# A change to a kernel

A Trainium2 kernel in Tile for eight cores. Each change is traced through the code before it is run; then its result is given, and at the end why.

## The inputs

From the reference program:

~~~python
kernel_name = 'mk_flamingo_gated_d1_seqx_r4_69a3da'
~~~

The reference program's inputs, by name, type and shape, before any split over the cores:

~~~text
x: bfloat16 [8, 256, 1024]
ctx_4096: bfloat16 [8, 256, 1024]
g_xattn: bfloat16 [1]
g_ffn: bfloat16 [1]
L0_xattn_Wt: bfloat16 [256, 256]
L0_xattn_Wp: bfloat16 [256, 256]
L0_xattn_Wg: bfloat16 [256, 256]
L0_xattn_Wz: bfloat16 [256, 32]
L0_xattn_gn_w: bfloat16 [256]
L0_xattn_gn_b: bfloat16 [256]
L0_ffn_A_w: bfloat16 [512, 1024]
L0_ffn_B_w: bfloat16 [1024, 512]
L0_ffn_Wq_w: bfloat16 [16, 1024]
L0_ffn_keys: bfloat16 [64, 16]
~~~

## The kernel

This version passes the check below. Parts that the changes do not touch are left out, as marked.

~~~python
import concourse.bass as bass
from concourse import mybir
from concourse.libnrt import PhysicalAddress, get_dma_mask_from_physical, logical_to_physical_core_id
FP32 = mybir.dt.float32
BF16 = mybir.dt.bfloat16
ACT = mybir.ActivationFunctionType
ALU = mybir.AluOpType
ET = mybir.EngineType
# ... lines 9 to 34 stand in the diff
        "x": (AX, None, None),
        "ctx_4096": (AX, None, None),
        "L0_ffn_A_w": (AX, None),
        "L0_ffn_B_w": (AX, None),
    }
def kernel(tc, ins, outs):
    nc = tc.nc
    out = outs[0]
    x_d = ins["x"][0]
    c_d = ins["ctx_4096"][0]
    v, s, g, te = nc.vector, nc.scalar, nc.gpsimd, nc.tensor
    HS = [slice(0, H), slice(H, D)]
    with tc.sbuf_pool(name="cst", bufs=1) as cp, tc.psum_pool(name="pa", bufs=7) as pa, tc.psum_pool(
        name="pw", bufs=1
    ) as pw:
        def ps(name, dt=FP32):
            return pa.tile([P, 512 if dt == FP32 else 1024], dt, name=name, tag="a")
        def sb(name, shape, dt=FP32):
            return cp.tile(shape, dt, name=name)
        def flat(t):
            return t.rearrange("p a b -> p (a b)")
        x_s = sb("x_s", [P, 2, D], BF16)
        c_s = sb("c_s", [P, 2, D], BF16)
        wt_n = sb("wt_n", [P, 2, C], BF16)
        wz_n = sb("wz_n", [P, 2, 32], BF16)
        wp_n = sb("wp_n", [P, 2, C], BF16)
        wg_n = sb("wg_n", [P, 2, C], BF16)
        a_n = sb("a_n", [80, D], BF16)
        amn = sb("amn", [80, 1])
        amb = sb("amb", [80, P], BF16)
        b_n = sb("b_n", [P, N], BF16)
# ... lines 66 to 73 stand in the diff
        wu = sb("wu", [P, H], BF16)
        ident = sb("ident", [P, P], BF16)
        identf = sb("identf", [P, P])
        grp = sb("grp", [P, P])
        dum = sb("dum", [P, 2])
# ... lines 79 to 94 stand in the diff
            g.memset(identf[:], 0.0)
            g.affine_select(out=identf[:], in_=identf[:], compare_op=ALU.not_equal, fill=1.0, base=0,
                            pattern=[[-1, P]], channel_multiplier=1)
            g.tensor_copy(out=ident[:], in_=identf[:])
            with nc.allow_non_contiguous_dma(reason="tiny"):
                g.dma_start(out=gts[:, 0:1], in_=ins["g_xattn"][:].partition_broadcast(P))
# ... lines 101 to 106 stand in the diff
            v.memset(keys_n[:, 0:64], 0.0)
            v.memset(grp[:], 0.0)
            for i in range(4):
                v.memset(grp[32 * i : 32 * i + 32, 32 * i : 32 * i + 32], 1.0 / 32.0)
            v.memset(cT[:, :, C : C + 1], 0.25)
            tiles = {}
            ops = {}
            def op(f):
                ops[f.__name__] = f
                return f
            def ev(name, dst, src):
                (s.copy if name in ON_ACT else v.tensor_copy)(out=dst, in_=src)
            def rpow(dst, src):
                g.tensor_tensor(out=dst, in0=src, in1=mhalf[:, 0 : dst.shape[1]], op=ALU.pow)
            def new(name, dt=FP32):
                tiles[name] = ps(name, dt)
                return tiles[name]
            def transp(name, n, src, rows=P, width=P):
                pt = new(name, BF16)
                for j in range(n):
                    te.transpose(pt[:, j * width : j * width + width], src(j), ident[0:width, 0:width])
                return pt
            def oct(pt):
                return pt[:].rearrange("p (a b) -> p a b", a=8)
            warm_t = pw.tile([P, H], FP32, name="warm_t", tag="w")
            def fill(n):
                for i in range(n):
                    te.matmul(warm_t[:], lhsT=wu[:, 0:P], rhs=wu[:], start=True, stop=True)
            def small(name, shape, dt=FP32):
                if name not in tiles:
                    tiles[name] = sb(name, shape, dt)
                return tiles[name]
            x1 = sb("x1", [P, 2, D], BF16)
# ... lines 140 to 155 stand in the diff
            def wzt():
                transp("wzt", 2, lambda j: wzb[:, j, :])
            @op
            def wzte():
                s.activation(out=flat(wzT[:]), in_=tiles["wzt"][:, 0:256], func=ACT.Copy, scale=32.0)
            @op
            def wc():
                pt = new("wc")
                for ct in range(2):
                    for ot in range(2):
                        te.matmul(pt[:, ct * C + ot * P : ct * C + ot * P + P],
                                  lhsT=wt_n[:, ot, ct * P : ct * P + P], rhs=wzT[:, ot, :], start=True, stop=True)
            @op
            def wce():
                ev("wce", flat(wcT_[:]), tiles["wc"][:])
            @op
            def wpp():
                transp("wpp", 4, lambda j: wp_n[:, j % 2, (j // 2) * P : (j // 2) * P + P])
            @op
            def wpTe():
                ev("wpTe", flat(wpT_[:]), tiles["wpp"][:, 0:512])
            @op
            def asum():
                if "asum" in ON_ACT:
                    s.activation(out=flat(x1[:])[0:80, 0:D], in_=a_n[:], func=ACT.Copy, scale=1.0 / D, accum_out=amn[:])
                else:
                    v.tensor_scalar(out=flat(x1[:])[0:80, 0:D], in0=a_n[:], scalar1=1.0 / D, scalar2=0.0, op0=ALU.mult,
                                    op1=ALU.add, accum_out=amn[:])
            @op
            def ac():
                v.tensor_scalar(out=amb[:], in0=wu[0:80, 0:P], scalar1=amn[:], scalar2=None, op0=ALU.subtract)
            @op
            def aS():
                pt = new("aS")
                for j in range(8):
                    te.matmul(pt[:, j * 64 : j * 64 + 64], lhsT=a_n[0:64, j * P : j * P + P], rhs=ident[0:64, 0:64],
                              start=True, stop=False)
                    te.matmul(pt[:, j * 64 : j * 64 + 64], lhsT=amb[0:64, :], rhs=ident[0:64, 0:64], start=False,
# ... lines 194 to 200 stand in the diff
                te.transpose(pt[0:80, 0:E], keys_n[:], ident[0:E, 0:E])
            @op
# ... lines 203 to 247 stand in the diff
                cc.wait_inc(cc.sems[-2], 16, acquire=[a_r[:]])
            @op
            def bS():
                transp("bS", 4, lambda j: b_n[:, j * P : j * P + P])
            @op
            def bSe():
                ev("bSe", flat(b_m[:]), tiles["bS"][:, 0:512])
            @op
            def bc3():
                cc.remote_dma_broadcast_einops(b_r[:].rearrange("p r a b -> p r (a b)"), flat(b_m[:]),
                                               remote_sem=cc.sems[-1], repeat="R p f -> S p R f")
                cc.wait_inc(cc.sems[-1], 16, acquire=[b_r[:]])
            def wcT(ct, t):
                return wcT_[:, ct, t * P : t * P + P]
            def wpT(ct, t):
                return wpT_[:, ct, t * P : t * P + P]
            wgT = sb("wgT", [P, 2, C], BF16)
            @op
            def wgp():
                transp("wgp", 4, lambda j: wg_n[:, j % 2, (j // 2) * P : (j // 2) * P + P])
            @op
            def wgTe():
                ev("wgTe", flat(wgT[:]), tiles["wgp"][:, 0:512])
            tg = sb("tg", [P, 2])
# ... lines 272 to 275 left out
            rx = sb("rx", [P, 2])
# ... lines 277 to 281 left out
            def tgop():
                s.activation(out=tg[:], in_=gts[:], func=ACT.Tanh)
            @op
            def S():
                pt = new("S")
                for t in range(2):
                    for dt in range(8):
                        te.matmul(pt[:, t : t + 1], lhsT=cT[:, dt, t * P : t * P + P], rhs=cT[:, dt, C : C + 1],
                                  start=(dt == 0), stop=(dt == 7))
            @op
            def Sse():
                v.tensor_scalar(out=cmn[:], in0=tiles["S"][:, 0:2], scalar1=4.0 / D, scalar2=None, op0=ALU.mult)
                v.tensor_copy(out=Ss[:], in_=tiles["S"][:, 0:2])
            @op
            def SSg():
                g.tensor_copy(out=SS[:, :, 0], in_=Ss[:])
                g.tensor_tensor(out=SS[:, :, 1], in0=Ss[:], in1=SS[:, :, 0], op=ALU.subtract)
            @op
# ... lines 300 to 313 stand in the diff
            @op
            def summ():
                pt = new("G")
                for k in range(2):
                    for t in range(2):
                        for ct in range(2):
                            te.matmul(pt[:, 4 * k + 2 * t : 4 * k + 2 * t + 2],
                                      lhsT=wcT(ct, t) if k else wgT[:, ct, t * P : t * P + P],
                                      rhs=SS[:, ct, :], start=(ct == 0), stop=(ct == 1))
            @op
            def suma():
                v.tensor_copy(out=flat(Gs[:]), in_=tiles["G"][:, 0:8])
            @op
            def sumb():
                v.tensor_tensor(out=G1[:], in0=Gs[:, :, 0], in1=Gs[:, :, 1], op=ALU.add)
            @op
            def sumc():
                v.tensor_scalar(out=ust[:, :, 0], in0=G1[:, 2:4], scalar1=4.0 / D, scalar2=None, op0=ALU.mult)
            at = sb("at", [P, 2])
            na = sb("na", [P, 2])
            junk = sb("junk", [P, C], BF16)
            gwh = sb("gwh", [P, 2])
            rc0 = sb("rc0", [P, 2])
            dmu = sb("dmu", [P, 2])
            sc = sb("sc", [P, 2])
            ck = sb("ck", [P, 2])
            @op
            def gates():
# ... lines 342 to 344 left out
            def gates2():
                v.tensor_scalar(out=rc0[:], in0=gnwb[:, 1, :], scalar1=tg[:, 0:1], scalar2=None, op0=ALU.mult)
                v.tensor_scalar(out=tf[:], in0=tg[:, 1:2], scalar1=2.0, scalar2=None, op0=ALU.mult)
            sq = sb("sq", [P, D], BF16)
            var = sb("var", [P, 2, 2])
            vsum = sb("vsum", [P, 2])
            r2 = sb("r2", [P, 2])
            def per_tile(t):
                tsl = slice(t * P, t * P + P)
                T = str(t)
                x1T = sb("x1T" + T, [P, 8, P], BF16)
                zg = sb("zg" + T, [P, N], BF16)
                zT = sb("zT" + T, [P, 4, P], BF16)
                y = sb("y" + T, [P, D], BF16)
                tiles["y" + T] = y
# ... lines 360 to 366 stand in the diff
                rs = sb("rs" + T, [P, 1])
                m8 = sb("m8" + T, [P, 16])
# ... lines 369 to 374 stand in the diff
                def o(name):
                    def deco(fn):
                        ops[name] = fn
                        return fn
                    return deco
                @o("xTp" + T)
                def _():
                    transp("xTp" + T, 8, lambda j: x_s[:, t, j * P : j * P + P])
                @o("cTp" + T)
                def _():
                    transp("cTp" + T, 8, lambda j: c_s[:, t, j * P : j * P + P])
                def half_ops(h):
                    k = T + str(h)
                    d4 = slice(4 * h, 4 * h + 4)
                    def quad(pt):
                        return pt[:, HS[h]].rearrange("p (a b) -> p a b", a=4)
                    @o("xT" + k + "e")
                    def _():
                        ev("xT" + k + "e", xT[:, d4, tsl], quad(tiles["xTp" + T]))
                    @o("cT" + k + "e")
                    def _():
                        ev("cT" + k + "e", cT[:, d4, tsl], quad(tiles["cTp" + T]))
                    @o("M" + k)
                    def _():
                        pt = new("M" + T) if h == 0 else tiles["M" + T]
                        for dt in range(4 * h, 4 * h + 4):
                            te.matmul(pt[:, 0 : C + 1], lhsT=xT[:, dt, tsl], rhs=cT[:, dt, :], start=(dt == 0),
                                      stop=(dt == 7))
# ... lines 403 to 405 left out
                def _():
                    for h in range(2):
                        v.bn_stats(out=xbn[:, t, 6 * h : 6 * h + 6], in_=x_s[:, t, HS[h]])
                @o("ag" + T)
                def _():
                    v.bn_aggr(out=xmv[:, t, :], in_=xbn[:, t, :])
                    v.tensor_scalar(out=xve[:, t : t + 1], in0=xmv[:, t, 1:2], scalar1=1e-5, scalar2=None,
                                    op0=ALU.add)
                @o("rx" + T)
                def _():
                    rpow(rx[:, t : t + 1], xve[:, t : t + 1])
                def h_ops(h):
                    @o("hc" + T + str(h))
                    def _():
                        hch, ch, xh = hc[:, t, HS[h]], c_s[:, t, HS[h]], x_s[:, t, HS[h]]
                        if "hc" + T + str(h) in ON_POOL:
                            g.tensor_tensor(out=hch, in0=ch, in1=tg[:, 0:1].to_broadcast([P, H]), op=ALU.mult)
                            g.tensor_tensor(out=hch, in0=hch, in1=xh, op=ALU.add)
                        else:
                            v.scalar_tensor_tensor(out=hch, in0=ch, scalar=tg[:, 0:1], in1=xh, op0=ALU.mult,
                                                   op1=ALU.add)
                h_ops(0)
                h_ops(1)
                @o("mh" + T)
                def _():
                    src = tiles["M" + T][:, 0 : C + 1]
                    if "mh" + T in ON_ACT:
                        s.activation(out=mh[:, t, :], in_=src, func=ACT.Identity, scale=rx[:, t : t + 1])
                    else:
                        v.tensor_scalar(out=mh[:, t, :], in0=src, scalar1=rx[:, t : t + 1], scalar2=None,
                                        op0=ALU.mult)
                def u_ops(h):
                    k = T + str(h)
                    @o("u" + k)
                    def _():
                        pt = new("u" + k)
                        for ct in range(2):
                            te.matmul(pt[:], lhsT=wcT(ct, t), rhs=c_s[:, ct, HS[h]], start=(ct == 0), stop=(ct == 1))
                    @o("usq" + k)
# ... lines 445 to 502 stand in the diff
                                           op0=ALU.mult, op1=ALU.mult, accum_out=at[:, t : t + 1])
                @o("na" + T)
                def _():
                    v.scalar_tensor_tensor(out=na[:, t : t + 1], in0=tiles["T1" + T][:, C : C + 1],
                                           scalar=G1[:, t : t + 1], in1=at[:, t : t + 1], op0=ALU.mult,
                                           op1=ALU.subtract)
                @o("gu" + T)
                def _():
                    pt = new("gp" + T)
                    te.matmul(pt[:, 0:3], lhsT=grp[:], rhs=ust[:, t, :], start=True, stop=True)
                @o("gva" + T)
                def _():
                    v.tensor_scalar(out=gjk[:], in0=tiles["gp" + T][:, 1:3], scalar1=1.0, scalar2=0.0, op0=ALU.mult,
                                    op1=ALU.add, accum_out=gus[:, 1:2])
                @o("gvb" + T)
                def _():
                    v.tensor_copy(out=gus[:, 0:1], in_=tiles["gp" + T][:, 0:1])
                @o("gvc" + T)
                def _():
                    v.scalar_tensor_tensor(out=gvr[:], in0=gus[:, 0:1], scalar=gus[:, 0:1], in1=gus[:, 1:2],
                                           op0=ALU.mult, op1=ALU.subtract)
                @o("gvd" + T)
                def _():
# ... lines 526 to 534 stand in the diff
                @o("sab" + T)
                def _():
                    v.tensor_tensor(out=aw[:], in0=ga_(), in1=gwh[:, t : t + 1], op=ALU.mult)
                @o("sac" + T)
                def _():
                    v.tensor_scalar(out=av[:], in0=av[:], scalar1=ga_(), scalar2=1e-5, op0=ALU.mult, op1=ALU.add)
                @o("rs" + T)
                def _():
                    rpow(rs[:], av[:])
                @o("sb" + T)
                def _():
                    v.tensor_tensor(out=sc[:, t : t + 1], in0=aw[:], in1=rs[:], op=ALU.mult)
                @o("rwa" + T)
                def _():
                    v.tensor_scalar(out=dmu[:, t : t + 1], in0=gus[:, 0:1], scalar1=sc[:, t : t + 1], scalar2=-1.0,
                                    op0=ALU.mult, op1=ALU.mult)
# ... lines 551 to 609 stand in the diff
                @o("vs" + T)
                def _():
                    v.scalar_tensor_tensor(out=vst, in0=var[:, t, 0:1], scalar=1e-5, in1=var[:, t, 1:2], op0=ALU.add,
                                           op1=ALU.add)
                @o("r2" + T)
                def _():
# ... lines 616 to 625 stand in the diff
                    v.max(out=m8[:, 8:16], in_=s1[:])
# ... lines 627 to 642 stand in the diff
                @o("f" + T)
                def _():
                    v.tensor_tensor(out=f[:], in0=f[:], in1=rt[:], op=ALU.mult)
                def g_ops(h):
                    k = T + str(h)
                    zsl, esl = slice(h * C, h * C + C), slice(h * 32, h * 32 + 32)
                    @o("zg" + k)
                    def _():
# ... lines 651 to 665 stand in the diff
                            pt = tiles["o" + k] if k == "00" or j else new("o" + k)
                            for nt in range(2 * j, 2 * j + 2):
                                te.matmul(pt[:], lhsT=zT[:, nt, :], rhs=b_r[:, 4 * h : 4 * h + 4, nt, :],
                                          start=(k != "00" and nt == 0), stop=(nt == 3))
                    o_part(0)
                    o_part(1)
                    if k == "00":
                        @o("res" + k)
                        def _():
                            te.matmul(new("o" + k)[:], lhsT=ident[:], rhs=x1[:, t, HS[h]], start=True, stop=False)
                    else:
                        @o("y" + k)
                        def _():
                            v.scalar_tensor_tensor(out=y[:, HS[h]], in0=tiles["o" + k][:], scalar=ck[:, t : t + 1],
                                                   in1=x1[:, t, HS[h]], op0=ALU.add, op1=ALU.add)
                    def y_part(j):
                        name = "y" + k + str(j)
                        cols = slice(h * H + j * C, h * H + j * C + C)
                        src = slice(j * C, j * C + C)
                        @o(name)
                        def _():
                            if name in ON_ACT:
                                s.activation(out=y[:, cols], in_=tiles["o" + k][:, src], func=ACT.Identity,
                                             bias=ck[:, t : t + 1])
                            else:
                                v.tensor_scalar(out=y[:, cols], in0=tiles["o" + k][:, src],
                                                scalar1=ck[:, t : t + 1], scalar2=None, op0=ALU.add)
                    if k == "00":
                        y_part(0)
                        y_part(1)
                g_ops(0)
                g_ops(1)
            per_tile(0)
# ... lines 699 to 706 stand in the diff
                    root = PhysicalAddress.from_phys(
# ... lines 708 to 728 stand in the diff
~~~

## The check

Each version is built for the chip and then run in the instruction-level simulator with its race detector on. The run must end, and the outputs must be finite and agree with the reference within bounds. A version can fail by a data race, a semaphore race, a deadlock, NaN or inf, wrong values, a read of memory that it has not written, or a refusal by the build. The simulator fills memory that was never written with NaN and refuses most reads of bytes that still belong to an earlier tile. Tile gives a tile its slot at its first write; tiles of one tag take their slots in the order in which the code first writes them, while other ready work may be reordered; a deadlock over slots is found when the kernel is built.

## Change 1, to the kernel above

~~~diff
--- before.py
+++ after.py
@@ -9,26 +9,24 @@
 P = 128
 C, D, N, E, R = 256, 1024, 512, 64, 8
 H = 512
-CHUNKS = [(0, 0, 512), (0, 512, 1024), (1, 0, 512), (1, 512, 1024)]
 AX = ("core_a", "core_b", "hbm")
 ORDER = """
-fill.5 bn0 xTp0 xTp1 xT01e bn1 xT00e cTp0 xT10e ag0 cTp1 cT00e wzbg xT11e cT10e fill.1 wpp ag1 rx0 cT01e M10
-cT11e tgop rx1 wpTe kt wzt S kte hc01 wzte wgp asum M00 Sse gates wc wgTe SSg M11 gates2 wce hc10 hc00 M01 mh1
-u01 hh0 mh0 ac summ u00 uh01 usq01 T10 uh00 hmg usq00 suma sumb RR sumc at0 gu0 RRe na0 aS gvb0 gva0 gvc0 ga0
-aSe gvd0 crx coh0 coa0 saa0 cod0 sab0 sac0 coc0 bc2 coe0 cob0 rs0 cof0 u10 cRe xRe hc11 sb0 She u11 usq10 x101
-T11 vsa0 x103 usq11 vsb0 x100 x102 Su gu1 at1 Sue xq00 vsc0 bS gvb1 na1 xq00e r20 gva1 xq03 spx0 ga1 gvc1 bSe
-mx0 gvd1 xq01 mr0 xq02 saa1 z00 xq01e my0 bc3 sac1 xq02e ms0 sab1 rs1 rt0 z01 xq03e mk0 sm0 z02 ex0 sb1 x110
-res00 rc0 bma1 z030 f0 x111 xq10 z031 zg00 xq10e xq11 zg01 xq11e zq00 z10 rwa0 bmb1 zq00e x112 var10 zq01 x113
-o000 zq01e spx1 var11 xq12 mx1 o001 mr1 rwb0 xq12e o010 vs1 y001 y000 r21 xq13 my1 o011 ms1 xq13e g0 mk1 rwa1
-z11 sm1 y01 ex1 z12 rc1 rt1 g1 z130 f1 rwb1 z131 zg10 zg11 fill.1 zq10 zq10e zq11 zq11e o100 o101 o110 y10
-o111 g2 y11 g3
+fill.5 wzbg wzt wzte cTp0 cTp1 cT00e tgop cT01e bn0 xTp0 cT10e wc cT11e hc00 xTp1 xT01e xT00e bn1 wgp xT10e S
+M00 xT11e Sse wpp wce ag0 M10 SSg wgTe wpTe rx0 M01 ag1 hc11 asum summ rx1 M11 suma hc01 mh0 u00 mh1 ml0 u01
+usq00 ml1 T1h0 sumb ac usq01 kt sumc T1l0 aS kte at0 gates2 gu0 na0 qk aSe T1h1 gvb0 gva0 qke ga0 gvc0 T1l1
+bc2 gvd0 gates bS saa0 u11 sac0 sab0 bSe at1 rs0 u10 usq11 hmg sb0 na1 x100 usq10 hc10 x101 fill.2 gu1 xq00
+gva1 gvb1 xq00e0 bma0 xq01 gvc1 xq00e1 bmb0 ga1 gvd1 var01 xq01e1 xq01e0 bc3 saa1 fill.1 sp00 sac1 sp01 var00
+rwa0 z000 sab1 rs1 mx0 rwb0 mr0 z010 sm0 my0 vs0 sb1 ms0 z001 r20 x110 res00 x111 ex0 xq10 z011 ge0 xq10e0 rt0
+xq10e1 rc0 xq11 bma1 f0 bmb1 zg00 z100 xq11e1 xq11e0 zg01 zq00 var11 sp10 sp11 zq00e zq01 var10 o000 zq01e mx1
+rwa1 mr1 o001 sm1 vs1 o010 r21 y001 y000 o011 my1 g0 ex1 ms1 z110 ge1 rt1 y01 z101 z111 rc1 g1 f1 zg10 zg11
+fill.1 zq10 rwb1 zq10e zq11 zq11e o100 o101 o110 y10 o111 g2 y11 g3
 """.split()
 ON_ACT = set("""
-RRe Sue aSe asum bSe cRe cT00e cT01e mh1 wce wpTe xT00e xT01e xT10e xT11e xq00e xq01e xq02e xq03e xq10e xq11e
-xq12e xq13e y000 zq00e zq11e
+aSe asum bSe cT01e cT10e cT11e kte mh1 wce wpTe xT00e xT10e xT11e xq00e0 xq00e1 xq10e0 xq10e1 xq11e0 xq11e1
+y001 zq11e
 """.split())
 ON_POOL = set("""
-hc10 hc11
+hc00 hc01 hc10
 """.split())
 def input_shard_spec():
     return {
@@ -66,8 +64,9 @@
         gnwb = sb("gnwb", [P, 2, 2], BF16)
         gts = sb("gts", [P, 2], BF16)
         keys_n = sb("keys_n", [E, 80], BF16)
-        a_m = sb("a_m", [P, 512], BF16)
-        a_r = sb("a_r", [P, 8, 512], BF16)
+        a_m = sb("a_m", [P, 576], BF16)
+        a_r = sb("a_r", [P, 8, 576], BF16)
+        wq_n = sb("wq_n", [80, P], BF16)
         b_m = sb("b_m", [P, 4, P], BF16)
         b_r = sb("b_r", [P, 8, 4, P], BF16)
         recv = sb("recv", [P, 8, 2, D], BF16)
@@ -79,16 +78,20 @@
         mhalf = sb("mhalf", [P, 2])
         xT = sb("xT", [P, 8, C], BF16)
         cT = sb("cT", [P, 8, C + 1], BF16)
-        with tc.collective(replica_groups=[list(range(8))], shared_outs=[a_r[:], b_r[:], recv[:]], sems=4 * len(CHUNKS) + 2) as cc, tc.manual_schedule():
+        with tc.collective(replica_groups=[list(range(8))], shared_outs=[a_r[:], b_r[:], recv[:]], sems=18) as cc, tc.manual_schedule():
             dma = nc.sync.dma_start
-            for t in range(2):
-                dma(out=x_s[:, t, :], in_=x_d[t * P : (t + 1) * P, :])
-            for t in range(2):
-                dma(out=c_s[:, t, :], in_=c_d[t * P : (t + 1) * P, :])
-            for dst, nm in ((wz_n, "Wz"), (wt_n, "Wt"), (wp_n, "Wp"), (wg_n, "Wg")):
+            def load(dst, nm):
                 dma(out=dst[:], in_=ins["L0_xattn_" + nm][:].rearrange("(t p) c -> p t c", p=P))
+            load(wz_n, "Wz")
+            load(wt_n, "Wt")
+            for dst, src in ((c_s, c_d), (x_s, x_d)):
+                for t in range(2):
+                    dma(out=dst[:, t, :], in_=src[t * P : (t + 1) * P, :])
+            load(wp_n, "Wp")
+            load(wg_n, "Wg")
             dma(out=a_n[0:64, :], in_=ins["L0_ffn_A_w"][:])
             dma(out=b_n[:], in_=ins["L0_ffn_B_w"][:])
+            pid = g.partition_id()
             v.memset(wu[:], 0.0)
             v.memset(dum[:], 0.0)
             s.activation(out=dum[:], in_=dum[:], func=ACT.Exp)
@@ -101,6 +104,7 @@
                 g.dma_start(out=gts[:, 1:2], in_=ins["g_ffn"][:].partition_broadcast(P))
                 g.dma_start(out=keys_n[:, 64:80], in_=ins["L0_ffn_keys"][:])
                 g.dma_start(out=a_n[64:80, :], in_=ins["L0_ffn_Wq_w"][:])
+                g.dma_start(out=wq_n[64:80, :], in_=ins["L0_ffn_Wq_w"][:, bass.ds(pid * P, P)])
                 g.dma_start(out=gnwb[:, 0, :], in_=ins["L0_xattn_gn_w"][:].rearrange("(t p) -> p t", p=P))
                 g.dma_start(out=gnwb[:, 1, :], in_=ins["L0_xattn_gn_b"][:].rearrange("(t p) -> p t", p=P))
             v.memset(mhalf[:], -0.5)
@@ -140,16 +144,12 @@
             wzb = sb("wzb", [P, 2, P], BF16)
             wzT = sb("wzT", [P, 2, P], BF16)
             wcT_ = sb("wcT_", [P, 2, C], BF16)
-            wpT_ = sb("wpT_", [P, 2, C])
+            wpT_ = sb("wpT_", [P, 2, C], BF16)
             keysT = sb("keysT", [80, E], BF16)
-            wR = sb("wR", [P, 8, E], BF16)
-            cRs = sb("cRs", [P, 2, E], BF16)
-            Sh = sb("Sh", [P, 2, E])
-            Sus = sb("Sus", [P, 2, E])
             @op
             def wzbg():
                 for ot in range(2):
-                    g.tensor_tensor(out=wzb[:, ot, :].rearrange("p (a b) -> p a b", a=4),
+                    v.tensor_tensor(out=wzb[:, ot, :].rearrange("p (a b) -> p a b", a=4),
                                     in0=grp[:].rearrange("p (a b) -> p a b", a=4),
                                     in1=wz_n[:, ot, :].unsqueeze(1).to_broadcast([P, 4, 32]), op=ALU.mult)
             @op
@@ -194,7 +194,7 @@
                               stop=True)
             @op
             def aSe():
-                ev("aSe", a_m[:], tiles["aS"][:, 0:512])
+                ev("aSe", a_m[:, 0:512], tiles["aS"][:, 0:512])
             @op
             def kt():
                 pt = new("kt", BF16)
@@ -203,45 +203,13 @@
             def kte():
                 ev("kte", keysT[64:80, :], tiles["kt"][64:80, 0:E])
             @op
-            def RR():
-                pt = new("RR")
-                for dt in range(8):
-                    te.matmul(pt[:, dt * E : dt * E + E], lhsT=a_n[64:80, dt * P : dt * P + P], rhs=keysT[64:80, :],
-                              start=True, stop=False)
-                    te.matmul(pt[:, dt * E : dt * E + E], lhsT=amb[64:80, :], rhs=keysT[64:80, :], start=False,
-                              stop=True)
-            @op
-            def RRe():
-                ev("RRe", flat(wR[:]), tiles["RR"][:])
-            @op
-            def crx():
-                pt = new("cx")
-                for k, src in enumerate((cT, xT)):
-                    for t in range(2):
-                        o_ = (2 * k + t) * E
-                        for dt in range(8):
-                            te.matmul(pt[:, o_ : o_ + E], lhsT=src[:, dt, t * P : t * P + P], rhs=wR[:, dt, :],
-                                      start=(dt == 0), stop=(dt == 7))
-            @op
-            def cRe():
-                ev("cRe", flat(cRs[:]), tiles["cx"][:, 0 : 2 * E])
-            @op
-            def xRe():
-                v.tensor_copy(out=flat(Sh[:]), in_=tiles["cx"][:, 2 * E : 4 * E])
-            @op
-            def She():
-                v.scalar_tensor_tensor(out=flat(Sh[:]), in0=tiles["cx"][:, 0 : 2 * E], scalar=tg[:, 0:1],
-                                       in1=flat(Sh[:]), op0=ALU.mult, op1=ALU.add)
-            @op
-            def Su():
-                pt = new("Su")
-                for t in range(2):
-                    for ct in range(2):
-                        te.matmul(pt[:, t * E : t * E + E], lhsT=wcT(ct, t), rhs=cRs[:, ct, :], start=(ct == 0),
-                                  stop=(ct == 1))
-            @op
-            def Sue():
-                ev("Sue", flat(Sus[:]), tiles["Su"][:, 0 : 2 * E])
+            def qk():
+                pt = new("qk")
+                te.matmul(pt[:, 0:E], lhsT=wq_n[64:80, :], rhs=keysT[64:80, :], start=True, stop=False)
+                te.matmul(pt[:, 0:E], lhsT=amb[64:80, :], rhs=keysT[64:80, :], start=False, stop=True)
+            @op
+            def qke():
+                ev("qke", a_m[:, 512:576], tiles["qk"][:, 0:E])
             @op
             def bc2():
                 cc.remote_dma_broadcast_einops(a_r[:], a_m[:], remote_sem=cc.sems[-2], repeat="R p f -> S p R f")
@@ -300,14 +268,11 @@
             def hmg():
                 g.tensor_scalar(out=hm[:], in0=cmn[:], scalar1=tg[:, 0:1], scalar2=None, op0=ALU.mult)
                 g.tensor_tensor(out=hm[:], in0=hm[:], in1=xmv[:, :, 0], op=ALU.add)
-            mh = sb("mh", [P, 2, C + 1])
+            mh = sb("mh", [P, 2, C + 1], BF16)
+            ml = sb("ml", [P, 2, C + 1], BF16)
             hc = sb("hc", [P, 2, D], BF16)
             ujk = sb("ujk", [P, H], BF16)
-            ujk2 = sb("ujk2", [P, H], BF16)
             ust = sb("ust", [P, 2, 3])
-            uh = sb("uh", [P, 2])
-            hh = sb("hh", [P, 1])
-            co = sb("co", [P, 4])
             nb = sb("nb", [P, 2])
             Gs = sb("Gs", [P, 4, 2])
             G1 = sb("G1", [P, 4])
@@ -360,7 +325,6 @@
                 gus = sb("gus" + T, [P, 2])
                 gvr = sb("gvr" + T, [P, 1])
                 gjk = sb("gjk" + T, [P, 2])
-                sp = sb("sp" + T, [P, E])
                 rt = sb("rt" + T, [P, 1])
                 av = sb("av" + T, [P, 1])
                 aw = sb("aw" + T, [P, 1])
@@ -369,6 +333,7 @@
                 s1 = sb("s1" + T, [P, E])
                 s2 = sb("s2" + T, [P, E])
                 ex = sb("ex" + T, [P, E])
+                sm = sb("sm" + T, [P, E])
                 ge = sb("ge" + T, [P, E])
                 ss = sb("ss" + T, [P, 1])
                 f = sb("f" + T, [P, 1])
@@ -445,58 +410,56 @@
                     def _():
                         s.activation(out=ujk[:], in_=tiles["u" + k][:], func=ACT.Square, scale=1.0 / 32.0,
                                      accum_out=ust[:, t, 1 + h : 2 + h])
-                    @o("uh" + k)
-                    def _():
-                        v.scalar_tensor_tensor(out=ujk2[:], in0=tiles["u" + k][:], scalar=2.0 / D,
-                                               in1=hc[:, t, HS[h]], op0=ALU.mult, op1=ALU.mult,
-                                               accum_out=uh[:, h : h + 1])
-                def q_ops(q):
-                    k = T + str(q)
-                    h = q // 2
-                    cols = slice(q * C, q * C + C)
-                    d2 = (2 * q, 2 * q + 1)
                     @o("x1" + k)
                     def _():
-                        v.scalar_tensor_tensor(out=x1[:, t, cols],
-                                               in0=tiles["u" + T + str(h)][:, (q % 2) * C : (q % 2) * C + C],
-                                               scalar=sc[:, t : t + 1], in1=hc[:, t, cols], op0=ALU.mult,
-                                               op1=ALU.add)
+                        v.scalar_tensor_tensor(out=x1[:, t, HS[h]], in0=tiles["u" + k][:], scalar=sc[:, t : t + 1],
+                                               in1=hc[:, t, HS[h]], op0=ALU.mult, op1=ALU.add)
                     @o("xq" + k)
                     def _():
-                        pt = new("xq" + T, BF16) if q == 0 else tiles["xq" + T]
-                        for j in d2:
-                            te.transpose(pt[:, j * P : j * P + P], x1[:, t, j * P : j * P + P], ident[:])
+                        transp("xq" + k, 4, lambda j: x1[:, t, (4 * h + j) * P : (4 * h + j) * P + P])
+                    def x1T_evac(i):
+                        q = 2 * h + i
+                        @o("xq" + k + "e" + str(i))
+                        def _():
+                            ev("xq" + k + "e" + str(i), flat(x1T[:, 2 * q : 2 * q + 2, :]),
+                               tiles["xq" + k][:, i * C : i * C + C])
+                    x1T_evac(0)
+                    x1T_evac(1)
                     @o("xq" + k + "e")
                     def _():
-                        ev("xq" + k + "e", flat(x1T[:, 2 * q : 2 * q + 2, :]), tiles["xq" + T][:, cols])
-                    def z_part(name, halves):
-                        @o(name)
+                        ev("xq" + k + "e", flat(x1T[:, 4 * h : 4 * h + 4, :]), tiles["xq" + k][:, 0:H])
+                    @o("sp" + k)
+                    def _():
+                        pt = new("sp" + T) if h == 0 else tiles["sp" + T]
+                        for dt in range(4 * h, 4 * h + 4):
+                            te.matmul(pt[:, 0:E], lhsT=x1T[:, dt, :], rhs=a_r[:, dt, 512:576], start=(dt == 0),
+                                      stop=(dt == 7))
+                    def z_part(c):
+                        @o("z" + k + str(c))
                         def _():
-                            for c in halves:
-                                zk = "z" + T + "ab"[c]
-                                pt = new(zk) if q == 0 else tiles[zk]
-                                for dt in d2:
-                                    te.matmul(pt[:, 0:C], lhsT=x1T[:, dt, :],
-                                              rhs=a_r[:, 4 * c : 4 * c + 4, dt * 64 : dt * 64 + 64],
-                                              start=(dt == 0), stop=(dt == 7))
-                    if q < 3:
-                        z_part("z" + k, (0, 1))
-                    else:
-                        z_part("z" + k + "0", (0,))
-                        z_part("z" + k + "1", (1,))
-                for q in range(4):
-                    q_ops(q)
-                @o("spx" + T)
-                def _():
-                    v.scalar_tensor_tensor(out=sp[:], in0=Sus[:, t, :], scalar=sc[:, t : t + 1], in1=Sh[:, t, :],
-                                           op0=ALU.mult, op1=ALU.add)
+                            zk = "z" + T + "ab"[c]
+                            pt = new(zk) if h == 0 else tiles[zk]
+                            for dt in range(4 * h, 4 * h + 4):
+                                te.matmul(pt[:, 0:C], lhsT=x1T[:, dt, :],
+                                          rhs=a_r[:, 4 * c : 4 * c + 4, dt * 64 : dt * 64 + 64],
+                                          start=(dt == 0), stop=(dt == 7))
+                    z_part(0)
+                    z_part(1)
                 u_ops(0)
                 u_ops(1)
-                @o("T1" + T)
-                def _():
-                    pt = new("T1" + T)
-                    for ct in range(2):
-                        te.matmul(pt[:, 0 : C + 1], lhsT=wpT(ct, t), rhs=mh[:, ct, :], start=(ct == 0), stop=(ct == 1))
+                @o("ml" + T)
+                def _():
+                    v.scalar_tensor_tensor(out=ml[:, t, :], in0=tiles["M" + T][:, 0 : C + 1],
+                                           scalar=rx[:, t : t + 1], in1=mh[:, t, :], op0=ALU.mult, op1=ALU.subtract)
+                def t1_ops(k, w):
+                    @o("T1" + k + T)
+                    def _():
+                        pt = new("T1" + T) if k == "h" else tiles["T1" + T]
+                        for ct in range(2):
+                            te.matmul(pt[:, 0 : C + 1], lhsT=wpT(ct, t), rhs=w[:, ct, :],
+                                      start=(k == "h" and ct == 0), stop=(k == "l" and ct == 1))
+                t1_ops("h", mh)
+                t1_ops("l", ml)
                 @o("at" + T)
                 def _():
                     v.scalar_tensor_tensor(out=junk[:], in0=tiles["T1" + T][:, 0:C], scalar=64.0, in1=wg_n[:, t, :],
@@ -526,9 +489,9 @@
                     v.tensor_scalar(out=gvr[:], in0=gvr[:], scalar1=0.0, scalar2=-0.25, op0=ALU.min, op1=ALU.mult)
                 @o("ga" + T)
                 def _():
-                    te.matmul(tiles["gp" + T][:, 4:5], lhsT=grp[:], rhs=na[:, t : t + 1], start=True, stop=True)
+                    te.matmul(new("ga" + T)[:, 0:1], lhsT=grp[:], rhs=na[:, t : t + 1], start=True, stop=True)
                 def ga_():
-                    return tiles["gp" + T][:, 4:5]
+                    return tiles["ga" + T][:, 0:1]
                 @o("saa" + T)
                 def _():
                     v.tensor_tensor(out=av[:], in0=ga_(), in1=gvr[:], op=ALU.mult)
@@ -551,59 +514,23 @@
                 @o("rwb" + T)
                 def _():
                     v.tensor_tensor(out=ck[:, t : t + 1], in0=dmu[:, t : t + 1], in1=rc0[:, t : t + 1], op=ALU.add)
-                @o("hh" + T)
-                def _():
-                    s.activation(out=sq[:], in_=hc[:, t, :], func=ACT.Square, scale=1.0 / 32.0, accum_out=hh[:])
                 um = ust[:, t, 0:1]
                 hmt = hm[:, t : t + 1]
-                @o("coa" + T)
-                def _():
-                    v.tensor_tensor(out=co[:, 0:1], in0=ust[:, t, 1:2], in1=ust[:, t, 2:3], op=ALU.add)
-                @o("cob" + T)
-                def _():
-                    v.tensor_tensor(out=co[:, 1:2], in0=uh[:, 0:1], in1=uh[:, 1:2], op=ALU.add)
-                @o("coh" + T)
-                def _():
-                    v.tensor_scalar(out=co[:, 2:3], in0=hh[:], scalar1=1e-5, scalar2=None, op0=ALU.add)
-                @o("coc" + T)
-                def _():
-                    v.scalar_tensor_tensor(out=co[:, 2:3], in0=hmt, scalar=hmt, in1=co[:, 2:3], op0=ALU.mult,
-                                           op1=ALU.subtract)
-                @o("cod" + T)
-                def _():
-                    v.tensor_scalar(out=co[:, 3:4], in0=um, scalar1=hmt, scalar2=2.0, op0=ALU.mult, op1=ALU.mult)
-                @o("coe" + T)
-                def _():
-                    v.scalar_tensor_tensor(out=co[:, 0:1], in0=um, scalar=um, in1=co[:, 0:1], op0=ALU.mult,
-                                           op1=ALU.subtract)
-                @o("cof" + T)
-                def _():
-                    v.tensor_tensor(out=co[:, 1:2], in0=co[:, 3:4], in1=co[:, 1:2], op=ALU.subtract)
                 @o("bma" + T)
                 def _():
-                    v.scalar_tensor_tensor(out=nb[:, 0:1], in0=um, scalar=sc[:, t : t + 1], in1=hmt, op0=ALU.mult,
+                    v.scalar_tensor_tensor(out=nb[:, t : t + 1], in0=um, scalar=sc[:, t : t + 1], in1=hmt, op0=ALU.mult,
                                            op1=ALU.add)
                 @o("bmb" + T)
                 def _():
-                    v.tensor_scalar(out=nb[:, 1:2], in0=nb[:, 0:1], scalar1=-1.0 / 32.0, scalar2=None, op0=ALU.mult)
+                    v.tensor_scalar(out=nb[:, t : t + 1], in0=nb[:, t : t + 1], scalar1=-1.0 / 32.0, scalar2=None, op0=ALU.mult)
                 def var_ops(h):
                     @o("var" + T + str(h))
                     def _():
                         s.activation(out=sq[:, HS[h]], in_=x1[:, t, HS[h]], func=ACT.Square, scale=1.0 / 32.0,
-                                     bias=nb[:, 1:2], accum_out=var[:, t, h : h + 1])
+                                     bias=nb[:, t : t + 1], accum_out=var[:, t, h : h + 1])
                 var_ops(0)
                 var_ops(1)
-                st = sc[:, t : t + 1]
                 vst = vsum[:, t : t + 1]
-                @o("vsa" + T)
-                def _():
-                    v.tensor_scalar(out=vst, in0=co[:, 0:1], scalar1=st, scalar2=co[:, 1:2], op0=ALU.mult, op1=ALU.add)
-                @o("vsb" + T)
-                def _():
-                    v.tensor_scalar(out=vst, in0=vst, scalar1=st, scalar2=co[:, 2:3], op0=ALU.mult, op1=ALU.add)
-                @o("vsc" + T)
-                def _():
-                    v.tensor_scalar(out=vst, in0=vst, scalar1=-1.0, scalar2=1e-5, op0=ALU.mult, op1=ALU.max)
                 @o("rt" + T)
                 def _():
                     v.tensor_tensor(out=rt[:], in0=r2[:, t : t + 1], in1=tf[:], op=ALU.mult)
@@ -616,10 +543,10 @@
                     rpow(r2[:, t : t + 1], vsum[:, t : t + 1])
                 @o("mx" + T)
                 def _():
-                    v.max(out=m8[:, 0:8], in_=sp[:])
+                    v.max(out=m8[:, 0:8], in_=tiles["sp" + T][:, 0:E])
                 @o("mr" + T)
                 def _():
-                    v.match_replace(out=s1[:], in_to_replace=m8[:, 0:8], in_values=sp[:],
+                    v.match_replace(out=s1[:], in_to_replace=m8[:, 0:8], in_values=tiles["sp" + T][:, 0:E],
                                     imm_value=-3e38)
                 @o("my" + T)
                 def _():
@@ -627,16 +554,17 @@
                 @o("ms" + T)
                 def _():
                     v.match_replace(out=s2[:], in_to_replace=m8[:, 8:16], in_values=s1[:], imm_value=-3e38)
-                @o("mk" + T)
-                def _():
-                    v.tensor_scalar(out=s2[:], in0=s2[:], scalar1=-2.9e38, scalar2=-1e30, op0=ALU.is_gt, op1=ALU.mult)
                 @o("sm" + T)
                 def _():
-                    v.scalar_tensor_tensor(out=ge[:], in0=sp[:], scalar=m8[:, 0:1], in1=s2[:], op0=ALU.subtract,
-                                           op1=ALU.add)
+                    v.tensor_scalar(out=sm[:], in0=tiles["sp" + T][:, 0:E], scalar1=m8[:, 0:1], scalar2=None,
+                                    op0=ALU.subtract)
                 @o("ex" + T)
                 def _():
-                    s.activation(out=ex[:], in_=ge[:], func=ACT.Exp, scale=r2[:, t : t + 1], accum_out=ss[:])
+                    s.activation(out=ex[:], in_=sm[:], func=ACT.Exp, scale=r2[:, t : t + 1])
+                @o("ge" + T)
+                def _():
+                    v.scalar_tensor_tensor(out=ge[:], in0=s2[:], scalar=-2.9e38, in1=ex[:], op0=ALU.is_le,
+                                           op1=ALU.mult, accum_out=ss[:])
                 @o("rc" + T)
                 def _():
                     v.reciprocal(out=f[:], in_=ss[:])
@@ -651,15 +579,13 @@
                         v.scalar_tensor_tensor(
                             out=zg[:, zsl].rearrange("p (e r) -> p e r", r=R),
                             in0=tiles["z" + T + "ab"[h]][:, 0:C].rearrange("p (e r) -> p e r", r=R), scalar=f[:],
-                            in1=ex[:, esl].unsqueeze(2).to_broadcast([P, 32, R]), op0=ALU.mult, op1=ALU.mult)
+                            in1=ge[:, esl].unsqueeze(2).to_broadcast([P, 32, R]), op0=ALU.mult, op1=ALU.mult)
                     @o("zq" + k)
                     def _():
-                        pt = new("zq" + T, BF16) if h == 0 else tiles["zq" + T]
-                        for j in range(2 * h, 2 * h + 2):
-                            te.transpose(pt[:, j * P : j * P + P], zg[:, j * P : j * P + P], ident[:])
+                        transp("zq" + k, 2, lambda j: zg[:, (2 * h + j) * P : (2 * h + j) * P + P])
                     @o("zq" + k + "e")
                     def _():
-                        ev("zq" + k + "e", flat(zT[:, 2 * h : 2 * h + 2, :]), tiles["zq" + T][:, zsl])
+                        ev("zq" + k + "e", flat(zT[:, 2 * h : 2 * h + 2, :]), tiles["zq" + k][:, 0:C])
                     def o_part(j):
                         @o("o" + k + str(j))
                         def _():
@@ -699,8 +625,8 @@
             per_tile(1)
             GROUPS = [(1,), (2, 4), (3, 5), (6, 7)]
             GROUP_OF = {r: i for i, grp_ in enumerate(GROUPS) for r in grp_}
-            def gather(t, c0, c1, n):
-                rows, cols = slice(t * P, t * P + P), slice(c0, c1)
+            def gather(t, h):
+                rows = slice(t * P, t * P + P)
                 y = tiles["y" + str(t)]
                 for arm in tc.SwitchCoreId([ET.Pool, ET.SP]):
                     rank = arm.logical % 8
@@ -708,21 +634,26 @@
                         logical_to_physical_core_id(arm.logical - rank, arm.node_id_4, trn_type="TRN2"))
                     if rank:
                         mask = get_dma_mask_from_physical(arm.pa.phys, root.phys)
-                        cc.remote_dma(recv[:, rank, t, cols], y[:, cols], remote_sem=cc.sems[4 * n + GROUP_OF[rank]],
-                                      pid=root.pnc, routing_id=root.rid, dma_engine_mask=mask)
+                        cc.remote_dma(recv[:, rank, t, HS[h]], y[:, HS[h]],
+                                      remote_sem=cc.sems[8 * t + 4 * h + GROUP_OF[rank]], pid=root.pnc,
+                                      routing_id=root.rid, dma_engine_mask=mask)
                     else:
-                        cc.wait_entry_barrier(synchronizes=[recv[:, :, t, cols]])
-                        dma(out=out[0, rows, cols], in_=y[:, cols])
-                        for i, ranks in enumerate(GROUPS):
+                        def others(k, i):
+                            ranks = GROUPS[i]
                             rk = slice(ranks[0], ranks[-1] + 1, max(1, ranks[-1] - ranks[0]))
-                            cc.wait_inc(cc.sems[4 * n + i], sum(16 if r < 4 else 8 for r in ranks),
-                                        acquire=[recv[:, r, t, cols] for r in ranks])
-                            dma(out=out[rk, rows, cols].rearrange("b p d -> p b d"), in_=recv[:, rk, t, cols])
-            for n, (t, c0, c1) in enumerate(CHUNKS):
-                ops["g" + str(n)] = lambda t=t, c0=c0, c1=c1, n=n: gather(t, c0, c1, n)
+                            cc.wait_inc(cc.sems[8 * t + 4 * k + i], sum(16 if r < 4 else 8 for r in ranks),
+                                        acquire=[recv[:, r, t, HS[k]] for r in ranks])
+                            dma(out=out[rk, rows, HS[k]].rearrange("b p d -> p b d"), in_=recv[:, rk, t, HS[k]])
+                        cc.wait_entry_barrier(synchronizes=[recv[:, :, t, HS[h]]])
+                        dma(out=out[0, rows, HS[h]], in_=y[:, HS[h]])
+                        for k, i in ((0, 0), (0, 1)) if h == 0 else ((0, 2), (0, 3), (1, 0), (1, 1), (1, 2), (1, 3)):
+                            others(k, i)
+            for t in range(2):
+                for h in range(2):
+                    ops["g" + str(2 * t + h)] = lambda t=t, h=h: gather(t, h)
             for name in ORDER:
                 if name[0:5] == "fill.":
                     fill(int(name[5:]))
                 else:
                     ops.pop(name)()
-            assert all(n[0:2] in ("hc", "hp", "hq", "uh", "hh", "co", "bm", "va", "vs") for n in ops), ops.keys()
+            assert all(n[0:2] in ("hp", "hq", "xq") for n in ops), ops.keys()
~~~

### Trace

1. Hunks, in order.
 - CHUNKS is dropped and ORDER, ON_ACT and ON_POOL are rewritten.
 - `a_m`/`a_r` grow from 512 to 576 columns; `wq_n` is new.
 - `sems=18`; loads are reordered; `pid` is added, with a DMA of one Wq slice.
 - `wpT_` becomes BF16; `wR`, `cRs`, `Sh`, `Sus` go; `wzbg` moves to Vector.
 - `aSe` writes columns 0:512; `RR`…`Sue` become `qk`/`qke`.
 - `mh` becomes BF16 with a residual `ml`; `uh`, `hh`, `co` go; `sm` is added.
 - `x1`/`xq` go by halves; `sp` is a matmul in PSUM; `z` parts and `T1h`/`T1l` split.
 - `ga` gets its own PSUM tile; `nb` is indexed by t; `ge` masks after Exp; `zq` is a tile per half.
 - `gather` loops over (t, h) with deferred waits; the final assert narrows.

2. Semaphores. Is `sems=18` still enough? The old count was 4*4+2 = 18. The new index is `8 * t + 4 * h + GROUP_OF[rank]`, from 0 to 8+4+3 = 15; `sems[-2]` is 16 and `sems[-1]` is 17, so nothing overlaps.

3. Deferred waits on rank 0. g0 waits (k,i) = (0,0),(0,1), so sems 0 and 1. g1 waits (0,2),(0,3),(1,0..3), so sems 2..7. g2 waits 8,9 and g3 waits 10..15. Each is waited once, for the unchanged sum: group (1,) 16, (2,4) 24, (3,5) 24, (6,7) 16. Does g1 read half 0 without an acquire? `acquire=[recv[:, r, t, HS[k]] for r in ranks]` uses the same k as the following DMA, and half 0's entry barrier ran in g0. Senders wait for nothing from rank 0 beyond what they did before.

4. ORDER against the registered ops. `pop` raises on a duplicate or a missing name. Going through per_tile for T=0 and T=1, every name appears once: `ml0 ml1`, `T1h0 T1l0 T1h1 T1l1`, `sp00 sp01 sp10 sp11`, the eight z names, `ge0 ge1`, `vs0 vs1`, `bma`/`bmb` for both, and `var` four times. Left over are `xq00e`, `xq01e`, `xq10e`, `xq11e`, which the assert admits by "xq". `hc` is no longer exempt, and all four hc names are in ORDER.

5. PSUM slots, tag "a", bufs=7. Is any first write placed where seven tiles are live, with their last readers later?
 - At M00: xTp1, wc, wgp, S, M0, five. At M10: wgp, M0, wpp, M1, four.
 - At aS: u00, u01, T10, kt, aS, five; kte drops one; gu0 makes five; na0 frees T10; qk makes five.
 - T1h1 comes after aSe: u00, u01, gp0, qk, T11, five.
 - At u11: u00, u01, T11, ga0, bS, u11, six, the peak. sac0/sab0 free ga0 and bSe frees bS before u10, five.
 - At z000: u11, u10, ga1, sp0, z0a, five. At z001: four. At res00: u11, z0a, z0b, o00, four. At z100: z0b, o00, xq11, z1a, four.
 The count never reaches seven before a release, so no slot cycle forms. The passing code already keeps u01 past seven later allocations, so strict rotation is not what the builder uses.

6. Each core's Wq slice. `wq_n[64:80, :]` is loaded from `[:, bass.ds(pid * P, P)]`; `pid` is taken on Pool and the DMA is Pool's own. For pid 0 it covers 0:128, for pid 7 it covers 896:1024, inside D. qk contracts partitions 64:80: lhsT [16,128], keysT [16,64], then `amb[64:80, :]` holding minus the row mean. Only rows 64:80 of `wq_n` are read. The row `a_r[:, dt, 512:576]` therefore holds D chunk dt if source rank equals pid. `gather` uses `arm.logical % 8` as rank in the single group range(8). The inside of `partition_id` is not shown.

7. Is `a_m` whole before bc2? ORDER gives `aS … qk aSe … qke … bc2`, and 0:512 plus 512:576 fill it. `kte` precedes qk, and `asum`, `ac` precede aS. `asum` now takes its Vector branch: bf16 output into x1 as scratch and fp32 `amn`, the same form as `gva`. x1 is first truly written at x100, later on the same engine, with the dependence tracked by Tile.

8. `gates2` now precedes `gates`. Its printed reads are `gnwb` and `tg`, and it writes `rc0`, `tf`. The lines of `gates` are left out; `sab0`, which reads `gwh`, still follows it.

9. T1. mh1 and mh0 precede T1h0, and ml0, ml1 precede T1l0. The group opens at `k == "h" and ct == 0` and closes at `k == "l" and ct == 1`; between them kt runs in another bank. Both operands are now BF16, and the residual `M*rx - mh` restores the precision lost by `mh`. `ml` takes one PSUM tensor (M) and one SBUF tensor (mh), which keeps to the one-PSUM-input limit the Trainium skill's PSUM page sets for VectorE.

10. Router scores. sp00 needs x1T blocks 0..3 (xq00e0/e1) and sp01 blocks 4..7 (xq01e0/e1); both come earlier. q = 2h+i gives blocks 4h+2i, from columns i*256 of the half tile, so the layout agrees. `mx`, `mr`, `sm` each read one fp32 PSUM input. `ms` leaves -3e38 in the top 16; `is_le` -2.9e38 makes 1 there, times ex, with the sum in `ss`: the same masked softmax as before. r20 precedes ex0, and ms0 and ex0 precede ge0.

11. Variance of tile 0. `vs0` reads var00 and var01, both earlier. Square(x1/32 - mean/32) summed over 1024 columns gives the variance. `nb` is per t, so bma1 does not overwrite tile 0's bias. hmg and sb0 precede bma0.

12. Engine moves. `wzbg` on Vector reads two SBUF inputs starting at partition 0, after the grp memsets. Pool's hc00/hc01 touch only SBUF and follow tgop. Could cT00e (Vector) and cT01e (ScalarE) collide in one bank? Both read the one tile `cTp0`; Tile serializes two engines on a bank within a tensor, and the old y000/y001 split was the same case.

13. `ga` matmuls into its own tile, so its start no longer touches gp's bank. zq00/zq01 are separate tiles, read at 0:256. SBUF: a_r +1024, a_m +128, wq_n +256 and sm +512 bytes, against about 4 KiB removed.

14. Weighing. Nothing printed fails. The riskiest new access is `a_r[:, dt, 512:576]`, closed by `repeat="R p f -> S p R f"` together with `bass.ds(pid * P, P)`, provided core id equals group rank. The doubt left is that numbering, and the rounding near the top-16 cut. The forecast is that this version passes.

Verdict before the run: it passes the check (chance of passing: 82 in 100).

### Result

The version passed the check.

## Why change 1 passed

A near version read memory that it had not written, or went out of bounds:

~~~text
concourse.bass_interp.WorkerFailure: Worker process crashed during simulation: 2 (exit code 1), 3 (exit code 1), 4 (exit code 1), 5 (exit code 1), 6 (exit code 1), 7 (exit code 1), 8 (exit code 1)
Worker 2 raised RuntimeError: Attempt to read data for sbuf tensor y0_211 (id: 73) accessed memory that's uninitialized
(The other workers' errors are in this exception's `raised`, and on stderr.)
~~~

From that version to this one:

~~~diff
--- before.py
+++ after.py
@@ -12,20 +12,20 @@
 AX = ("core_a", "core_b", "hbm")
 ORDER = """
-fill.5 wzbg wzt wzte cTp0 cTp1 cT01e cT00e bn0 tgop wc cT11e xTp0 cT10e hc10 xTp1 xT01e xT00e wpp bn1 xT10e
-wgp M00 wce M10 asum ag0 M01 xT11e rx0 ag1 S hc00 wpTe M11 rx1 mh0 u00 Sse wgTe mh1 SSg ac u01 ml0 usq00 hmg
-ml1 summ hc01 T1h0 usq01 suma kt T1l0 sumb sumc aS gates2 kte at0 gu0 gates qk na0 aSe bS gva0 gvb0 qke ga0
-gvc0 T1h1 bSe bc2 gvd0 T1l1 saa0 u10 sac0 at1 rs0 u11 na1 usq10 sab0 bc3 hc11 sb0 x101 usq11 x100 fill.2 xq01
-gu1 ga1 bma0 xq01e0 gvb1 xq00 gva1 xq01e1 gvc1 bmb0 xq00e0 xq00e1 gvd1 var01 saa1 fill.1 sp00 sac1 sp01 sab1
-z000 rwa0 rs1 mx0 var00 mr0 z001 sm0 my0 sb1 ms0 z010 vs0 x110 r20 z011 x111 ex0 xq10 ge0 xq10e0 xq11 rt0
-xq10e1 rc0 bma1 res00 f0 xq11e0 bmb1 zg00 z100 xq11e1 zg01 var11 zq00 sp10 zq00e zq01 sp11 var10 zq01e o000
-mx1 mr1 o001 vs1 rwb0 sm1 r21 o010 y000 y001 o011 rt1 ex1 my1 g0 rwa1 ms1 z101 ge1 y01 z110 rc1 z111 f1 zg10
-zg11 zq10 rwb1 zq10e zq11 zq11e o100 o101 o110 y10 o111 y11 g1
+fill.5 wzbg wzt wzte cTp0 cTp1 cT00e tgop cT01e bn0 xTp0 cT10e wc cT11e hc00 xTp1 xT01e xT00e bn1 wgp xT10e S
+M00 xT11e Sse wpp wce ag0 M10 SSg wgTe wpTe rx0 M01 ag1 hc11 asum summ rx1 M11 suma hc01 mh0 u00 mh1 ml0 u01
+usq00 ml1 T1h0 sumb ac usq01 kt sumc T1l0 aS kte at0 gates2 gu0 na0 qk aSe T1h1 gvb0 gva0 qke ga0 gvc0 T1l1
+bc2 gvd0 gates bS saa0 u11 sac0 sab0 bSe at1 rs0 u10 usq11 hmg sb0 na1 x100 usq10 hc10 x101 fill.2 gu1 xq00
+gva1 gvb1 xq00e0 bma0 xq01 gvc1 xq00e1 bmb0 ga1 gvd1 var01 xq01e1 xq01e0 bc3 saa1 fill.1 sp00 sac1 sp01 var00
+rwa0 z000 sab1 rs1 mx0 rwb0 mr0 z010 sm0 my0 vs0 sb1 ms0 z001 r20 x110 res00 x111 ex0 xq10 z011 ge0 xq10e0 rt0
+xq10e1 rc0 xq11 bma1 f0 bmb1 zg00 z100 xq11e1 xq11e0 zg01 zq00 var11 sp10 sp11 zq00e zq01 var10 o000 zq01e mx1
+rwa1 mr1 o001 sm1 vs1 o010 r21 y001 y000 o011 my1 g0 ex1 ms1 z110 ge1 rt1 y01 z101 z111 rc1 g1 f1 zg10 zg11
+fill.1 zq10 rwb1 zq10e zq11 zq11e o100 o101 o110 y10 o111 g2 y11 g3
 """.split()
 ON_ACT = set("""
-aSe asum bSe cT00e cT10e cT11e mh0 mh1 wce wpTe xT00e xT10e xq00e1 xq01e0 xq01e1 xq10e0 xq10e1 xq11e0 xq11e1
-y000
+aSe asum bSe cT01e cT10e cT11e kte mh1 wce wpTe xT00e xT10e xT11e xq00e0 xq00e1 xq10e0 xq10e1 xq11e0 xq11e1
+y001 zq11e
 """.split())
 ON_POOL = set("""
-hc01 hc10 hc11
+hc00 hc01 hc10
 """.split())
 def input_shard_spec():
@@ -626,5 +626,5 @@
             GROUPS = [(1,), (2, 4), (3, 5), (6, 7)]
             GROUP_OF = {r: i for i, grp_ in enumerate(GROUPS) for r in grp_}
-            def gather(t, n):
+            def gather(t, h):
                 rows = slice(t * P, t * P + P)
                 y = tiles["y" + str(t)]
@@ -635,28 +635,21 @@
                     if rank:
                         mask = get_dma_mask_from_physical(arm.pa.phys, root.phys)
-                        for h in range(2):
-                            cc.remote_dma(recv[:, rank, t, HS[h]], y[:, HS[h]],
-                                          remote_sem=cc.sems[8 * t + 4 * h + GROUP_OF[rank]], pid=root.pnc,
-                                          routing_id=root.rid, dma_engine_mask=mask)
+                        cc.remote_dma(recv[:, rank, t, HS[h]], y[:, HS[h]],
+                                      remote_sem=cc.sems[8 * t + 4 * h + GROUP_OF[rank]], pid=root.pnc,
+                                      routing_id=root.rid, dma_engine_mask=mask)
                     else:
-                        def own(h):
-                            dma(out=out[0, rows, HS[h]], in_=y[:, HS[h]])
-                        def others(h, i):
+                        def others(k, i):
                             ranks = GROUPS[i]
                             rk = slice(ranks[0], ranks[-1] + 1, max(1, ranks[-1] - ranks[0]))
-                            cc.wait_inc(cc.sems[8 * t + 4 * h + i], sum(16 if r < 4 else 8 for r in ranks),
-                                        acquire=[recv[:, r, t, HS[h]] for r in ranks])
-                            dma(out=out[rk, rows, HS[h]].rearrange("b p d -> p b d"), in_=recv[:, rk, t, HS[h]])
-                        cc.wait_entry_barrier(synchronizes=[recv[:, :, t, :]])
-                        own(0)
-                        others(0, 0)
-                        others(0, 1)
-                        own(1)
-                        others(0, 2)
-                        others(0, 3)
-                        for i in range(4):
-                            others(1, i)
-            ops["g0"] = lambda: gather(0, 0)
-            ops["g1"] = lambda: gather(1, 1)
+                            cc.wait_inc(cc.sems[8 * t + 4 * k + i], sum(16 if r < 4 else 8 for r in ranks),
+                                        acquire=[recv[:, r, t, HS[k]] for r in ranks])
+                            dma(out=out[rk, rows, HS[k]].rearrange("b p d -> p b d"), in_=recv[:, rk, t, HS[k]])
+                        cc.wait_entry_barrier(synchronizes=[recv[:, :, t, HS[h]]])
+                        dma(out=out[0, rows, HS[h]], in_=y[:, HS[h]])
+                        for k, i in ((0, 0), (0, 1)) if h == 0 else ((0, 2), (0, 3), (1, 0), (1, 1), (1, 2), (1, 3)):
+                            others(k, i)
+            for t in range(2):
+                for h in range(2):
+                    ops["g" + str(2 * t + h)] = lambda t=t, h=h: gather(t, h)
             for name in ORDER:
                 if name[0:5] == "fill.":
~~~

The place most easily broken is the send of y0's second half before it exists. Under T="0", `y000` and `y001` write columns 0:512 of y0, and `y01` writes 512:1024. The passing ORDER reads `y001 y000 o011 my1 g0 … y01 … g1`, and each gather reads one half of y: `cc.remote_dma(recv[:, rank, t, HS[h]], y[:, HS[h]]`, with `ops["g" + str(2 * t + h)]`. So g0 touches only the half already written, and g1 follows `y01`. For tile 1, `y10` precedes g2 and `y11` precedes g3.

The near version also placed g0 before `y01`, but its `gather(t, n)` ran `for h in range(2)` and sent both halves. No write of y0[:, HS[1]] was yet traced, so Tile had nothing to make that send depend on. The message, `sbuf tensor y0_211 … uninitialized`, matches this. Workers 2 to 8 crashed, likely the seven sending ranks. Rank 0's `own(1)` stood equally early; that worker is not listed.

The deciding rule comes from the code's order and the message: a read traced before its write gets no wait for it. The receiving side stays matched too: each `others(k, i)` acquires the same `HS[k]` that its DMA reads.

On a chip. No chip run of this version is shown, and a pass in the simulator leaves that open.

The trace in hindsight. The forecast was right. Step 3 checked the waits and step 4 the names, but no step set the writers of y against g0 to g3, so the riskiest read was left unclosed; step 14 named `a_r` instead.

Step 7 is false: "`asum` now takes its Vector branch". `asum` stands in the new ON_ACT, so it is a ScalarE activation. "later on the same engine" falls with it: x100 is on Vector. Tile's tracked dependence still orders them.

Step 13's "about 4 KiB removed" recounts to 4,892 bytes, with mh's shrinkage and ml cancelling at 1,028 each.

Steps 6 and 8 leaned on unshown code, `partition_id` and `gates`; the pass settles both doubts for the simulator, and the top-16 rounding.

To carry over. When a send is moved ahead of part of its source's writers, match the exact columns each send reads with the operations traced before it, because a write traced later gives the send nothing to wait for.
